# A change to a kernel

A Trainium2 kernel in raw Bass. Each change is traced through the code before it is run; then its result is given, and at the end why.

## The inputs

From the reference program:

~~~python
kernel_name = 'mk_adaln_d1_jaxref_r4_d2d41f'
~~~

The reference program's inputs, by name, type and shape:

~~~text
L0_attn_X: float32 [4, 512, 512]
L0_attn_W_in: float32 [512, 1536]
L0_attn_b_in: float32 [1536]
L0_attn_W_out: float32 [512, 512]
L0_attn_b_out: float32 [512]
L0_attn_gamma: float32 [512]
L0_attn_beta: float32 [512]
L0_ffn_W_up: float32 [512, 512]
L0_ffn_W_down: float32 [512, 512]
L0_ffn_W_gate: float32 [8, 512]
L0_ffn_W_expert: float32 [512, 512]
L0_c: float32 [4, 512]
L0_wmod: float32 [512, 3072]
~~~

## The kernel

This version passes the check below. Parts that the changes do not touch are left out, as marked.

~~~python
import concourse.bass as bass
from concourse import mybir
from contextlib import ExitStack
P = 128
B, S, D = 4, 512, 512
NT = S // P
NC = D // P
ROT = D // 4
NE = 8
NCOMP = 6
EPS = 1e-5
MIN_GATE = 0.25
IDENTITY_WEIGHT = 0.5
COL_GAMMA, COL_BETA, COL_BQ, COL_C, COL_WG = 0, NC, 2 * NC, 3 * NC, 3 * NC + NC * B
COLS = COL_WG + NC * NE
WK, WV, WQ, WO = range(4)
WUP, WEXP, WDOWN = WK, WV, WQ
KV_BANKS = ((0, 1), (2, 3))
Q_BANKS = (4, 5, 0, 1)
O_BANKS = (2, 3, 4, 5)
U_BANKS = (4, 5)
E_BANKS = (0, 1, 2, 3)
D_BANKS = (4, 5)
T_BANKS = (6, 7)
SMALL_BANK = 7
def build(nc, X, cols, ident, rot, w, wmod, brow, out):
    f32 = mybir.dt.float32
    f32r = mybir.dt.float32r
    ALU = mybir.AluOpType
    ACT = mybir.ActivationFunctionType
    x_rows = X.rearrange("b (t p) d -> (b t) p d", p=P)
    out_rows = out.rearrange("b (t p) d -> (b t) p d", p=P)
    x_batch = X.rearrange("b (t p) d -> b p t d", p=P)
    out_batch = out.rearrange("b (t p) d -> b p t d", p=P)
    ROW_CA, ROW_SA, ROW_GA, ROW_GB = range(4)
    mod_rows = nc.dram_tensor("mod_rows", (4, B, D), f32, kind="Internal").ap()
    ctx = ExitStack()
    with ctx:
        def sb(name, shape, dt=f32):
            return ctx.enter_context(nc.sbuf_tensor(name, shape, dt))
        def sem(name):
            return ctx.enter_context(nc.semaphore(name))
        w_hi = sb("w_hi", [P, 4, NC, D], f32r)
        w_lo = sb("w_lo", [P, 4, NC, D], f32r)
# ... lines 45 to 48 left out
        g_hi = sb("g_hi", [P, NC, S], f32r)
        g_lo = sb("g_lo", [P, NC, S], f32r)
        xs = sb("xs", [P, B * NT * D])
# ... lines 52 to 55 left out
        gate_bc = sb("gate_bc", [P, B * D])
# ... lines 57 to 64 left out
        tmp = sb("tmp", [P, NT, D])
        es = kv[:, :, 0, :]
# ... lines 67 to 107 left out
        ps = ctx.enter_context(nc.psum_tensor("ps", [P, 8, 512], f32))
# ... lines 109 to 115 left out
        w_in = [sem(f"w_in{i}") for i in range(7)]
# ... lines 117 to 125 left out
        mod_ps = sem("mod_ps")
        mod_sb = sem("mod_sb")
        whi_k, whi_v = sem("whi_k"), sem("whi_v")
        whi = sem("whi")
        wlo = sem("wlo")
        wlo_k, wlo_v = sem("wlo_k"), sem("wlo_v")
        ident_in = sem("ident_in")
        g2_s = sem("g2_s")
        gate_out = sem("gate_out")
        lg_t = sem("lg_t")
        lg_ps2 = sem("lg_ps2")
        bc_ps = sem("bc_ps")
        afold = sem("afold")
# ... lines 139 to 152 left out
        q_ps, q_full, q_his, q_los = (sem(n) for n in ("q_ps", "q_full", "q_his", "q_los"))
        o_ps, o_y, x2_s = sem("o_ps"), sem("o_y"), sem("x2_s")
        lg_ps, lg_s, top_s, ex_s, rsum_s = (sem(n) for n in ("lg_ps", "lg_s", "top_s", "ex_s", "rsum_s"))
        lg_sum = sem("lg_sum")
        u_ps, u_his, u_los = (sem(n) for n in ("u_ps", "u_his", "u_los"))
        e_ps, es_s = sem("e_ps"), sem("es_s")
        d_ps, d_y, out_s = sem("d_ps"), sem("d_y"), sem("out_s")
        out_dma = sem("out_dma")
        block = ctx.enter_context(nc.Block())
        FREE_NSQ, FREE_RNM, FREE_ACC, FREE_O, FREE_DY = 4, 2, 1, NT, 4
        def wait(eng, s, v):
            if not (isinstance(v, int) and v <= 0):
                eng.wait_ge(s, v)
        def tok(b, t):
            return bass.ds((b * NT + t) * D, D)
        def x_slot(b):
            return xs[:, b * NT * D:(b + 1) * NT * D]
        def wait_apart(eng, s, v):
            eng.wait_ge(s, v)
            eng.sem_inc(waits_done, 1)
        N_CONST = 3 * 16
        W_ORDER = (WK, WV, WQ, WO, WUP, WEXP, WDOWN)
        w_raw = (stage[:, 0, :], stage[:, 1, :], x_slot(2), stage[:, 0, :], stage[:, 1, :], stage[:, 0, :], stage[:, 1, :])
        @block.sync
        def _(sp):
            sp.dma_start(col[:], cols).then_inc(col_in, 16)
            for k in range(NC):
                sp.dma_start(x_slot(2)[:, k * D:(k + 1) * D], wmod[1][:, k * D:(k + 1) * D]).then_inc(ca_w[k], 16)
# ... lines 181 to 183 left out
            sp.dma_start(x_slot(1), wmod[2]).then_inc(wm_in[2], 16)
            sp.dma_start(gate_bc[:], wmod[4]).then_inc(wm_in[4], 16)
            sp.dma_start(idn[:], ident).then_inc(ident_in, 16)
            sp.wait_ge(mod_ps, 1)
# ... lines 188 to 190 left out
            for k in range(NC):
                for i in range(2):
                    sp.dma_start(w_raw[i][:, k * D:(k + 1) * D], w[i][:, k * D:(k + 1) * D]).then_inc(wkv_in[k][i], 16)
            sp.wait_ge(mod_ps, 5)
            sp.dma_start(w_raw[2], w[2]).then_inc(w_in[2], 16)
            sp.wait_ge(mod_sb, 2)
            sp.dma_start(mod_rows[ROW_CA], rows[:, 0, :]).then_inc(row_out, 16)
# ... lines 198 to 204 left out
            def load_x(b):
                sp.wait_ge(x_in, b * 16)
                sp.dma_start(x_slot(b).rearrange("p (t d) -> p t d", t=NT), x_batch[b]).then_inc(x_in, 16)
            def load_modulation(b):
                sp.wait_ge(h1_s, b * NT)
                sp.dma_start(ca_bc[:], mod_rows[ROW_CA, bass.ds(b, 1), :].to_broadcast([P, D])).then_inc(ca_in, 16)
                sp.dma_start(sa_bc[:], mod_rows[ROW_SA, bass.ds(b, 1), :].to_broadcast([P, D])).then_inc(ca_in, 16)
# ... lines 212 to 216 left out
            sp.wait_ge(wlo_k, NC)
            sp.dma_start(w_raw[3], w[3]).then_inc(w_in[3], 16)
            sp.wait_ge(row_out, 32)
            load_modulation(1)
            sp.wait_ge(wlo, 1)
            load_x(2)
            sp.wait_ge(mod_ps, 6)
            load_x(3)
            sp.wait_ge(wlo_v, NC)
            sp.dma_start(w_raw[4], w[4]).then_inc(w_in[4], 16)
            with sp.Fori(2, B) as b:
                load_modulation(b)
            sp.wait_ge(wlo, 2)
            sp.dma_start(w_raw[5], w[5]).then_inc(w_in[5], 16)
            sp.wait_ge(wlo, 3)
            sp.dma_start(w_raw[6], w[6]).then_inc(w_in[6], 16)
            sp.wait_ge(o_y, B * NT + FREE_O)
            for b in range(B):
                sp.dma_start(gate_bc[:, b * D:(b + 1) * D],
                             mod_rows[ROW_GB, b:b + 1, :].to_broadcast([P, D])).then_inc(gb_in, 16)
            with sp.Fori(0, B * NT) as i:
                sp.wait_ge(out_s, i + 1)
                sp.dma_start(out_rows[bass.ds(i, 1)].rearrange("o p d -> (o p) d"),
                             xs[:, bass.ds(i * D, D)]).then_inc(out_dma, 16)
            sp.wait_ge(out_dma, B * NT * 16)
        @block.gpsimd
        def _(pool):
            def power(dst, src, n, s):
                nc.gpsimd.tensor_tensor(dst, src, expo[:, 0:n], ALU.pow).then_inc(s, 1)
            def rstd_x(g):
                pool.wait_ge(xve_s, g + 1)
                power(xrs[:], xve[:], NT, xrs_s)
            def rstd_h(g, t0, n):
                pool.wait_ge(hve_s, g * NT + t0 + n)
                wait(pool, z_s, g * NT)
                nc.gpsimd.tensor_tensor(hrs[:, t0:t0 + n], hve[:, t0:t0 + n], expo[:, 0:n], ALU.pow).then_inc(hrs_s, n)
            def low_k(k):
                pool.wait_ge(whi_k, k + 1)
                nc.gpsimd.tensor_tensor(w_lo[:, WK, k, :], w_raw[0][:, k * D:(k + 1) * D],
                                        w_hi[:, WK, k, :].bitcast(f32), ALU.subtract).then_inc(wlo_k, 1)
            def weight(b, t):
                pool.wait_ge(nsq_s, (b * NT + t) * 2 + 2 + FREE_NSQ)
                power(rnm[:, t % 2, :], nsq[:, t % 2, :], 2, rnm_s)
                pool.wait_ge(rnm_s, b * NT + t + 1 + FREE_RNM)
                nc.gpsimd.tensor_tensor(wgt[:, t % 2:t % 2 + 1], rnm[:, t % 2, 0:1], rnm[:, t % 2, 1:2],
                                        ALU.mult).then_inc(wgt_s, 1)
            def residual(g, t):
                base = (g * NT + t) * 3
                h = h1[:, t * D:(t + 1) * D]
                pool.wait_ge(z_s, g * NT + t + 1)
                nc.gpsimd.tensor_tensor(h, h, bo_bc[:], ALU.add).then_inc(r_s, 1)
                wait_apart(pool, r_s, base + 1)
                nc.gpsimd.tensor_tensor(h, h, gate_bc[:, bass.ds(g * D, D)], ALU.mult).then_inc(r_s, 1)
                wait_apart(pool, r_s, base + 2)
                nc.gpsimd.tensor_tensor(xs[:, tok(g, t)], xs[:, tok(g, t)], h, ALU.add).then_inc(r_s, 1)
            def attention_out(b, t):
                wait_apart(pool, o_y, b * NT + t + 1 + FREE_O)
                if t == 0:
                    wait_apart(pool, r_s, (b * NT + NT) * 3)
                nc.gpsimd.tensor_tensor(xs[:, tok(b, t)], xs[:, tok(b, t)], tmp[:, t, :], ALU.add).then_inc(x2_s, 1)
            def scale_rows(g, t):
                pool.wait_ge(xn_s, g * NT + t + 1)
                pool.wait_ge(r_s, ((g - 1) * NT + t + 1) * 3)
                if t == 0:
                    pool.wait_ge(ca_in, g * 32)
                nc.gpsimd.tensor_tensor(h1[:, t * D:(t + 1) * D], z[:, t, :], ca_bc[:], ALU.mult).then_inc(scaled_s, 1)
            def attention(b, last):
                weight(b, 0)
                residual(b, 1)
                weight(b, 1)
                residual(b, 2)
                rstd_h(b + 1, 0, NT) if last else rstd_x(b + 1)
                weight(b, 2)
                residual(b, 3)
                weight(b, 3)
                if not last:
                    for t in range(NT):
                        scale_rows(b + 1, t)
                    rstd_h(b + 1, 0, 2)
                    rstd_h(b + 1, 2, 2)
                    residual(b + 1, 0)
                for t in range(NT):
                    attention_out(b, t)
# ... lines 300 to 311 left out
            attention(B - 1, True)
            def ffn_out(b, t):
                n = b * NT + t
                wait_apart(pool, d_y, n * 2 + 2 + FREE_DY)
                nc.gpsimd.tensor_tensor(xs[:, tok(b, t)], xs[:, tok(b, t)], tmp[:, t, :], ALU.add).then_inc(out_s, 1)
            with pool.Fori(0, B - 1) as b:
                rstd_h(b + B + 1, 0, NT)
                for t in range(NT):
                    ffn_out(b, t)
            for t in range(NT):
                ffn_out(B - 1, t)
        @block.scalar
        def _(act):
            def split_hi(i):
                act.wait_ge(w_in[i], 16)
                if i == 4:
                    act.wait_ge(kv_ps, B * NT)
                if i == 6:
                    act.wait_ge(q_ps, B * NC)
                nc.scalar.activation(w_hi[:, W_ORDER[i]].rearrange("p k n -> p (k n)"), w_raw[i], ACT.Copy).then_inc(whi, 1)
            def norm_sums(b, t):
                act.wait_ge(kv_sb, b * NT + t + 1)
                act.wait_ge(rnm_s, b * NT + t - 1 + FREE_RNM)
                for i in range(2):
                    act.wait_ge(nsq_s, (b * NT + t) * 2 + i + FREE_NSQ)
                    nc.scalar.activation(sqj[:], kv[:, t % 2, i, :], ACT.Square,
                                         accum_out=nsq[:, t % 2, i:i + 1]).then_inc(nsq_s, 1)
            def split_hi_k(k):
                act.wait_ge(wkv_in[k][0], 16)
                nc.scalar.activation(w_hi[:, WK, k, :], w_raw[0][:, k * D:(k + 1) * D], ACT.Copy).then_inc(whi_k, 1)
            def normalise_x(g, t0, n):
                act.wait_ge(xnm_s, g + 1)
                wait(act, t_ps, g * NC)
                for t in range(t0, t0 + n):
                    nc.scalar.activation(z[:, t, :], xs[:, tok(g, t)], ACT.Identity, bias=xnm[:, t:t + 1],
                                         scale=xrs[:, t:t + 1]).then_inc(xn_s, 1)
            def normalise(g, t0, n):
                act.wait_ge(hnm_s, g * NT + t0 + n)
                if t0 == 0:
                    wait(act, t_ps, g * NC)
                for t in range(t0, t0 + n):
                    src = h1[:, t * D:(t + 1) * D] if first_ln(g) else xs[:, tok(g_off(g), t)]
                    nc.scalar.activation(z[:, t, :], src, ACT.Identity, bias=hnm[:, t:t + 1],
                                         scale=hrs[:, t:t + 1]).then_inc(z_s, 1)
            def t_evac(g, c, ffn, after_q=False):
                n = g * NC + c
                act.wait_ge(t_ps, n + 1)
                if after_q and c < 2:
                    act.wait_ge(q_los, n - 1)
                else:
                    wait(act, t_los, n - 1)
                if ffn:
                    j = bass.ds((g - B) * NC + c, 1)
                    scale, bias = cb_col[:, j], sb_col[:, j]
                else:
                    scale, bias = col[:, COL_GAMMA + c:COL_GAMMA + c + 1], col[:, COL_BETA + c:COL_BETA + c + 1]
                nc.scalar.activation(full[:, c % 2, :], ps[:, T_BANKS[c % 2], :], ACT.Identity,
                                     bias=bias, scale=scale).then_inc(t_full, 1)
                act.wait_ge(t_full, n + 1)
                nc.scalar.activation(t_hi[:, c, :], full[:, c % 2, :], ACT.Copy).then_inc(t_his, 1)
            def q_evac(b, c):
                n = b * NC + c
                act.wait_ge(q_ps, n + 1)
                if c == 0:
                    act.wait_ge(ab_sb, b + 1)
# ... lines 377 to 381 left out
                                     bias=ab_col[:, c:c + 1], scale=a_col[:, c:c + 1]).then_inc(q_full, 1)
                act.wait_ge(q_full, n + 1)
                nc.scalar.activation(g_hi[:, c, :], full[:, c % 2, :], ACT.Copy).then_inc(q_his, 1)
            def u_evac(b, c):
                act.wait_ge(u_ps, b * NC + c + 1)
                nc.scalar.activation(g_hi[:, c, :], ps[:, U_BANKS[c % 2], :], ACT.Relu).then_inc(u_his, 1)
            def e_evac(b, t):
                act.wait_ge(e_ps, b * NT + t + 1)
                if t == 0:
                    act.wait_ge(rsum_s, b + 1)
                act.wait_ge(d_y, (b * NT + t - 2) * 2 + 1 + FREE_DY)
                nc.scalar.activation(es[:, t % 2, :], ps[:, E_BANKS[t], :], ACT.Copy,
                                     scale=rsum[:, t:t + 1]).then_inc(es_s, 1)
            def attention(b, last):
                state["first"] = not last
                for t in range(NT):
                    if isinstance(b, int) and b == 0 and t == 2:
                        split_hi(3)
                    norm_sums(b, t)
                    if t >= 2:
                        if last:
                            normalise(b + 1, t * 2 - 4, 2)
                        else:
                            normalise_x(b + 1, t * 2 - 4, 2)
                if last:
                    split_hi(4)
                    split_hi(5)
                for c in range(NC):
                    q_evac(b, c)
                if not last:
                    normalise(b + 1, 0, 2)
                    normalise(b + 1, 2, 2)
                for c in range(NC):
                    if c == 0:
                        act.wait_ge(q_ps, b * NC + NC)
                    t_evac(b + 1, c, last, after_q=True)
            state = {"first": True}
            def first_ln(g):
                return state["first"]
            def g_off(g):
                return g - B
# ... lines 423 to 442 left out
            def ffn(b, last):
                act.wait_ge(lg_ps, b + 1)
                nc.scalar.activation(lgt[:], ps[0:2 * NE, SMALL_BANK, :], ACT.Copy).then_inc(lg_t, 1)
                for c in range(NC):
                    u_evac(b, c)
                    if c == 1:
                        act.wait_ge(top_s, b * 5 + 5)
                        nc.scalar.activation(tex[:], tdif[:], ACT.Exp).then_inc(ex_s, 1)
                if not last:
                    normalise(b + B + 1, 0, NT)
                for c in range(NC):
                    if not last:
                        if c == 0:
                            act.wait_ge(e_ps, b * NT + NT)
                        t_evac(b + B + 1, c, True)
                    if c % 2 or last:
                        e_evac(b, c // 2 if not last else c)
                if not last:
                    e_evac(b, 2)
                    e_evac(b, 3)
            state["first"] = False
            with act.Fori(0, B - 1) as b:
                ffn(b, False)
            ffn(B - 1, True)
        @block.vector
        def _(dve):
            v = nc.vector
            def split_lo(i):
                dve.wait_ge(whi, i - 1)
                if i == 4:
                    dve.wait_ge(kv_ps, B * NT)
                r = W_ORDER[i]
                v.tensor_tensor(w_lo[:, r].rearrange("p k n -> p (k n)"), w_raw[i],
                                w_hi[:, r].rearrange("p k n -> p (k n)").bitcast(f32), ALU.subtract).then_inc(wlo, 1)
            def x_stats(g, t0, n):
                if t0 == 0:
                    dve.wait_ge(x_in, g * 16 + 16)
                for t in range(t0, t0 + n):
                    v.bn_stats(xst[:, t, :], xs[:, tok(g, t)]).then_inc(xst_s, 1)
            def x_aggr(g):
                for t in range(NT):
                    wait_apart(dve, xst_s, g * NT + t + 1)
                    v.bn_aggr(xmv[:, t, :], xst[:, t, :]).then_inc(xmv_s, 1)
                dve.wait_ge(xmv_s, g * NT + NT)
                v.tensor_scalar(xve[:], xmv[:, :, 1], EPS, None, ALU.add).then_inc(xve_s, 1)
            def x_shift(g):
                dve.wait_ge(xrs_s, g + 1)
                v.scalar_tensor_tensor(xnm[:], xmv[:, :, 0], -1.0, xrs[:], ALU.mult, ALU.mult).then_inc(xnm_s, 1)
            def h_row(g, t):
                n = g * NT + t
                h = h1[:, t * D:(t + 1) * D]
                if isinstance(g, int) and g == 0:
                    dve.wait_ge(scaled0_s, t + 1)
                    v.tensor_tensor(h, h, ps[:, 3, :], ALU.add).then_inc(h1_s, 1)
                else:
                    dve.wait_ge(scaled_s, n + 1 - NT)
                    v.tensor_tensor(h, h, sa_bc[:], ALU.add).then_inc(h1_s, 1)
            def h_stats(g, t):
                dve.wait_ge(h1_s, g * NT + t + 1)
                v.bn_stats(hst[:, t, :], h1[:, t * D:(t + 1) * D]).then_inc(hst_s, 1)
            def x2_rows(g, t):
                if t == 0:
                    wait_apart(dve, x2_s, (g - B + 1) * NT)
                v.bn_stats(hst[:, t, :], xs[:, tok(g - B, t)]).then_inc(hst_s, 1)
            def h_aggr(g, t0, n):
                for t in range(t0, t0 + n):
                    wait_apart(dve, hst_s, g * NT + t + 1)
                    v.bn_aggr(hmv[:, t, :], hst[:, t, :]).then_inc(hmv_s, 1)
                dve.wait_ge(hmv_s, g * NT + t0 + n)
                v.tensor_scalar(hve[:, t0:t0 + n], hmv[:, t0:t0 + n, 1], EPS, None, ALU.add).then_inc(hve_s, n)
            def h_shift(g, t0, n):
                dve.wait_ge(hrs_s, g * NT + t0 + n)
                v.scalar_tensor_tensor(hnm[:, t0:t0 + n], hmv[:, t0:t0 + n, 0], -1.0, hrs[:, t0:t0 + n],
                                       ALU.mult, ALU.mult).then_inc(hnm_s, n)
            def t_split(g, c):
                dve.wait_ge(t_his, g * NC + c + 1)
                v.tensor_tensor(t_lo[:, c, :], full[:, c % 2, :], t_hi[:, c, :].bitcast(f32),
                                ALU.subtract).then_inc(t_los, 1)
            def kv_rows(b, t):
                n = b * NT + t
                pair = KV_BANKS[t % 2]
                dve.wait_ge(kv_ps, n + 1)
                dve.wait_ge(nsq_s, (n - 1) * 2 + FREE_NSQ)
                v.tensor_tensor(kv[:, t % 2], ps[:, pair[0]:pair[0] + 2, :], bkv_bc[:], ALU.add).then_inc(kv_sb, 1)
            def kv_products(b, t):
                n = b * NT + t
                k, val = kv[:, t % 2, 0, :], kv[:, t % 2, 1, :]
                dve.wait_ge(kv_sb, n + 1)
                v.tensor_tensor(cross[:, 0:ROT], k[:, 0:ROT], val[:, ROT:2 * ROT], ALU.mult).then_inc(kcross, 1)
                v.tensor_tensor(cross[:, ROT:2 * ROT], k[:, ROT:2 * ROT], val[:, 0:ROT], ALU.mult).then_inc(kcross, 1)
                dve.wait_ge(kacc, n + FREE_ACC)
# ... lines 534 to 540 left out
                v.tensor_tensor(prod[:, D:D + 2 * ROT], prod[:, D:D + 2 * ROT], rot_sb[:, t, :],
                                ALU.mult).then_inc(krot, 1)
            def kv_sum(b, t):
                n = b * NT + t
                dve.wait_ge(krot, n * 3 + 3)
                dve.wait_ge(wgt_s, n + 1)
                if t == 0:
                    v.tensor_scalar(acc[:], prod[:], wgt[:, 0:1], None, ALU.mult).then_inc(kacc, 1)
                else:
                    dve.wait_ge(kacc, n + FREE_ACC)
                    v.scalar_tensor_tensor(acc[:], prod[:], wgt[:, t % 2:t % 2 + 1], acc[:],
                                           ALU.mult, ALU.add).then_inc(kacc, 1)
            def a_pairs(b):
                dve.wait_ge(kacc, b * NT + NT + FREE_ACC)
                blocks = acc[:].rearrange("p (g i r) -> p g i r", g=3, i=2)
                v.tensor_tensor(fold[:], blocks[:, 0:3:2, 0, :], blocks[:, 0:3:2, 1, :], ALU.add).then_inc(afold, 1)
                dve.wait_ge(afold, b * 3 + 1)
                v.tensor_tensor(pair[:, 0, :], fold[:, 0, :], fold[:, 1, :], ALU.add).then_inc(afold, 1)
                v.tensor_tensor(pair[:, 1, :], fold[:, 0, :], fold[:, 1, :], ALU.subtract).then_inc(afold, 1)
            def a_evac(b):
                dve.wait_ge(a_ps, b + 1)
                v.tensor_scalar(a_col[:], ps[:, SMALL_BANK, 0:NC], 1.0 - IDENTITY_WEIGHT, IDENTITY_WEIGHT,
                                ALU.mult, ALU.add).then_inc(a_sb, 1)
                dve.wait_ge(a_sb, b + 1)
                v.tensor_tensor(ab_col[:], a_col[:], col[:, COL_BQ:COL_BQ + NC], ALU.mult).then_inc(ab_sb, 1)
            def q_split(b, c):
                dve.wait_ge(q_his, b * NC + c + 1)
                v.tensor_tensor(g_lo[:, c, :], full[:, c % 2, :], g_hi[:, c, :].bitcast(f32),
                                ALU.subtract).then_inc(q_los, 1)
            def o_evac(b, t):
                n = b * NT + t
                dve.wait_ge(o_ps, n + 1)
                v.tensor_tensor(tmp[:, t, :], ps[:, O_BANKS[t], :], gate_bc[:, bass.ds(b * D, D)],
                                ALU.mult).then_inc(o_y, 1)
            def attention(b, last):
                for t in range(NT):
                    kv_rows(b, t)
                    if t > 0:
                        kv_sum(b, t - 1)
                    kv_products(b, t)
                    if t < 2 and not last:
                        x_stats(b + 1, 2 * t, 2)
                        if t == 1:
                            x_aggr(b + 1)
                    elif t < 2:
                        x2_rows(B, 2 * t)
                        x2_rows(B, 2 * t + 1)
                        if t == 1:
                            h_aggr(B, 0, NT)
                    elif t == 2 and last:
                        h_shift(B, 0, NT)
                    elif t == 2:
                        x_shift(b + 1)
                    if isinstance(b, int) and b == 0 and t == 2:
                        split_lo(3)
                kv_sum(b, NT - 1)
                a_pairs(b)
                if last:
                    a_evac(b)
                    q_split(b, 0)
                    q_split(b, 1)
                    split_lo(4)
                    q_split(b, 2)
                    q_split(b, 3)
                    split_lo(5)
                else:
                    dve.wait_ge(ca_in, b * 32 + 32)
                    h_row(b + 1, 0)
                    h_row(b + 1, 1)
                    a_evac(b)
                    h_stats(b + 1, 0)
                    h_stats(b + 1, 1)
                    q_split(b, 0)
                    h_aggr(b + 1, 0, 2)
                    h_row(b + 1, 2)
                    q_split(b, 1)
                    h_shift(b + 1, 0, 2)
                    h_row(b + 1, 3)
                    h_stats(b + 1, 2)
                    q_split(b, 2)
                    h_stats(b + 1, 3)
                    h_aggr(b + 1, 2, 2)
                    q_split(b, 3)
                    h_shift(b + 1, 2, 2)
                for c in range(NC):
                    t_split(b + 1, c)
                for t in range(NT):
                    o_evac(b, t)
# ... lines 629 to 634 left out
            dve.wait_ge(c_exp, 1)
            v.tensor_scalar(sc_t[:, 1, :], sc_t[:, 0, :], 1.0, None, ALU.add).then_inc(c_steps, 1)
            dve.wait_ge(c_steps, 1)
            v.reciprocal(sc_t[:, 2, :], sc_t[:, 1, :]).then_inc(c_steps, 1)
            dve.wait_ge(c_steps, 2)
            v.tensor_tensor(sc[:], sc_t[:, 2, :], col[:, COL_C:COL_C + NC * B], ALU.mult).then_inc(c_steps, 1)
            dve.wait_ge(wg_hi_s, 1)
            v.tensor_tensor(wg_r[:, :, NE:2 * NE], col[:, COL_WG:COLS].rearrange("p (k e) -> p k e", k=NC),
                            wg_r[:, :, 0:NE].bitcast(f32), ALU.subtract).then_inc(c_steps, 1)
            x_stats(0, 0, NT)
            x_aggr(0)
            dve.wait_ge(mod_ps, 1)
            v.tensor_scalar(rows[:, 0, :], ps[0:B, 0, :], 1.0, None, ALU.add).then_inc(mod_sb, 1)
            x_shift(0)
            dve.wait_ge(mod_ps, 2)
            v.tensor_copy(rows[:, 1, :], ps[0:B, 1, :]).then_inc(mod_sb, 1)
            def scale_row0(t):
                dve.wait_ge(bc_ps, 1)
                dve.wait_ge(xn_s, t + 1)
                v.tensor_tensor(h1[:, t * D:(t + 1) * D], z[:, t, :], ps[:, 2, :], ALU.mult).then_inc(scaled0_s, 1)
            scale_row0(0)
            scale_row0(1)
# ... lines 657 to 671 left out
            v.tensor_scalar(cb_col[:].rearrange("p (b c) -> p c b", c=NC),
                            ps[:, 0, 0:NC * B].rearrange("p (c b) -> p c b", c=NC), 1.0, None, ALU.add).then_inc(mod_sb, 1)
            h_shift(0, 2, 2)
            def split_v(k):
                raw, hi = w_raw[1][:, k * D:(k + 1) * D], w_hi[:, WV, k, :]
                dve.wait_ge(wkv_in[k][1], 16)
                v.tensor_copy(hi, raw).then_inc(whi_v, 1)
                dve.wait_ge(whi_v, k + 1)
                v.tensor_tensor(w_lo[:, WV, k, :], raw, hi.bitcast(f32), ALU.subtract).then_inc(wlo_v, 1)
            split_v(0)
            dve.wait_ge(g2_s, 1)
            v.tensor_scalar(sign, ps[0:B, 4:6, :], 0.0, 0.5, ALU.is_ge, ALU.subtract).then_inc(mod_sb, 1)
            dve.wait_ge(mod_sb, 4)
            v.scalar_tensor_tensor(gate_rows, gate_abs, 2 * MIN_GATE, sign, ALU.max, ALU.mult).then_inc(mod_sb, 1)
            t_split(0, 0)
            dve.wait_ge(mod_ps, 6)
            v.tensor_copy(sb_col[:].rearrange("p (b c) -> p c b", c=NC),
                          ps[:, 1, 0:NC * B].rearrange("p (c b) -> p c b", c=NC)).then_inc(mod_sb, 1)
            for c in range(1, NC):
                split_v(c)
                t_split(0, c)
            split_lo(2)
            dve.wait_ge(const_in, N_CONST)
            dve.wait_ge(row_out, 32)
            attention(0, False)
# ... lines 697 to 700 left out
            def routing(b):
                dve.wait_ge(lg_ps2, b + 1)
                v.tensor_copy(lg2[:], ps[:, SMALL_BANK, 0:NT * 2 * NE].rearrange("p (t e) -> p t e", t=NT)).then_inc(lg_s, 1)
                dve.wait_ge(lg_s, b * 2 + 1)
                v.tensor_tensor(lg[:], lg2[:, :, 0:NE], lg2[:, :, NE:2 * NE], ALU.add).then_inc(lg_s, 1)
                wait_apart(dve, lg_s, b * 2 + 2)
                for t in range(NT):
                    v.max(top8[:, t, :], lg[:, t, :]).then_inc(top_s, 1)
                dve.wait_ge(top_s, b * 5 + 4)
                v.tensor_tensor(tdif[:], top8[:, :, 0:2], top8[:, :, 0:1].to_broadcast([P, NT, 2]),
                                ALU.subtract).then_inc(top_s, 1)
            def routing_sum(b):
                dve.wait_ge(ex_s, b + 1)
                v.tensor_tensor(tsum[:], tex[:, :, 0], tex[:, :, 1], ALU.add).then_inc(lg_sum, 1)
                dve.wait_ge(lg_sum, b * 3 + 1)
                v.reciprocal(trec[:], tsum[:]).then_inc(lg_sum, 1)
                dve.wait_ge(lg_sum, b * 3 + 2)
                v.tensor_tensor(trw[:], tex[:], trec[:].rearrange("p (t o) -> p t o", o=1).to_broadcast([P, NT, 2]),
                                ALU.mult).then_inc(lg_sum, 1)
                dve.wait_ge(lg_sum, b * 3 + 3)
                v.tensor_tensor(rsum[:], trw[:, :, 0], trw[:, :, 1], ALU.add).then_inc(rsum_s, 1)
            def u_split(b, c):
                dve.wait_ge(u_his, b * NC + c + 1)
                v.scalar_tensor_tensor(g_lo[:, c, :], ps[:, U_BANKS[c % 2], :], 0.0, g_hi[:, c, :].bitcast(f32),
                                       ALU.max, ALU.subtract).then_inc(u_los, 1)
            def d_evac(b, t, last):
                n = b * NT + t
                y = tmp[:, t, :]
                dve.wait_ge(d_ps, n + 1)
                dve.wait_ge(es_s, n + 1)
                if last:
                    dve.wait_ge(out_s, n - 3)
                v.tensor_tensor(y, ps[:, D_BANKS[t % 2], :], es[:, t % 2, :], ALU.add).then_inc(d_y, 1)
                dve.wait_ge(d_y, n * 2 + 1 + FREE_DY)
                v.tensor_tensor(y, y, gate_bc[:, bass.ds(b * D, D)], ALU.mult).then_inc(d_y, 1)
            def ffn(b, last):
                for c in range(NC):
                    u_split(b, c)
                    if c == 0:
                        routing(b)
                    if not last:
                        x2_rows(b + B + 1, c)
                    if c == 1:
                        routing_sum(b)
                if not last:
                    h_aggr(b + B + 1, 0, NT)
                    h_shift(b + B + 1, 0, NT)
                dve.wait_ge(gb_in, B * 16)
                for c in range(NC):
                    if not last:
                        t_split(b + B + 1, c)
                    if c % 2 or last:
                        d_evac(b, c // 2 if not last else c, last)
                if not last:
                    d_evac(b, 2, last)
                    d_evac(b, 3, last)
            with dve.Fori(0, B - 1) as b:
                ffn(b, False)
            ffn(B - 1, True)
        @block.tensor
        def _(pe):
            mm = nc.tensor.matmul
            def three(dst, l_hi, l_lo, r_hi, r_lo, start, stop):
                mm(dst, l_hi, r_hi, start=start, stop=False)
                mm(dst, l_hi, r_lo, start=False, stop=False)
                return mm(dst, l_lo, r_hi, start=False, stop=stop)
            def mod_row(bank, src, sems):
                for k in range(NC):
                    pe.wait_ge(sems[k % len(sems)], 16)
                    last = mm(ps[0:B, bank, :], sc[:, k * B:(k + 1) * B], src[:, k * D:(k + 1) * D],
                              start=(k == 0), stop=(k == NC - 1))
                last.then_inc(mod_ps, 1)
            def mod_col(bank, src, s):
                pe.wait_ge(s, 16)
                for c in range(NC):
                    for k in range(NC):
                        last = mm(ps[:, bank, c * B:(c + 1) * B], src[:, k * D + c * P:k * D + (c + 1) * P],
                                  sc[:, k * B:(k + 1) * B], start=(k == 0), stop=(k == NC - 1))
                last.then_inc(mod_ps, 1)
            def transposes(g, c):
                if c == 0:
                    pe.wait_ge(z_s, g * NT + NT)
                wait(pe, t_full, g * NC + c - 1)
                for t in range(NT):
                    last = nc.tensor.transpose(ps[:, T_BANKS[c % 2], t * P:(t + 1) * P], z[:, t, c * P:(c + 1) * P], idn[:])
                last.then_inc(t_ps, 1)
# ... lines 787 to 795 left out
                    lo, hi = t_lo[:, k, t * P:(t + 1) * P], t_hi[:, k, t * P:(t + 1) * P]
                    for bank, r, split in zip(banks, (WK, WV), (wlo_k, wlo_v)):
                        if t == 0:
                            pe.wait_ge(split, k + 1)
                        last = three(ps[:, bank, :], hi, lo, w_hi[:, r, k, :], w_lo[:, r, k, :], k == 0, k == NC - 1)
                last.then_inc(kv_ps, 1)
            def feature_chunk(bank, r, c, s):
                for k in range(NC):
                    last = three(ps[:, bank, :], w_hi[:, r, k, c * P:(c + 1) * P], w_lo[:, r, k, c * P:(c + 1) * P],
                                 t_hi[:, k, :], t_lo[:, k, :], k == 0, k == NC - 1)
                last.then_inc(s, 1)
            def a_sums(b):
                pe.wait_ge(afold, b * 3 + 3)
                a = ps[:, SMALL_BANK, :]
                mm(a[:, 0:1], pair[:, 0, :], half[:, 1:2], start=True, stop=True)
                mm(a[:, 1:2], pair[:, 1, :], half[:, 1:2], start=True, stop=True)
                mm(a[:, 2:3], acc[:, 2 * P:3 * P], half[:, 0:1], start=True, stop=True)
                mm(a[:, 3:4], acc[:, 3 * P:4 * P], half[:, 0:1], start=True, stop=True).then_inc(a_ps, 1)
            def attention(b, last):
                for t in range(NT):
                    kv_tile(b, t)
                for c in range(NC):
                    if c == 2:
                        pe.wait_ge(kv_sb, b * NT + 3)
                    if c == 3:
                        a_sums(b)
                    if c == 0:
                        pe.wait_ge(wlo, 1)
                        pe.wait_ge(t_los, b * NC + NC)
                        pe.wait_ge(o_y, b * NT + FREE_O)
                    feature_chunk(Q_BANKS[c], WQ, c, q_ps)
                for c in range(NC):
                    pe.wait_ge(q_los, b * NC + c + 1)
                    for t in range(NT):
                        if c == 0 and t == 0:
                            pe.wait_ge(kv_sb, b * NT + NT)
                            pe.wait_ge(wlo, 2)
                        if c == 0 and t == 3:
                            pe.wait_ge(q_los, b * NC + 2)
                        done = three(ps[:, O_BANKS[t], :], g_hi[:, c, t * P:(t + 1) * P], g_lo[:, c, t * P:(t + 1) * P],
                                     w_hi[:, WO, c, :], w_lo[:, WO, c, :], c == 0, c == NC - 1)
                        if c == NC - 1:
                            done.then_inc(o_ps, 1)
                    if last:
                        if c == 0:
                            transposes(b + 1, 0)
                        if c < NC - 1:
                            transposes(b + 1, c + 1)
                    elif c == 2:
                        transposes(b + 1, 0)
                        transposes(b + 1, 1)
                    elif c == 3:
                        transposes(b + 1, 2)
                        transposes(b + 1, 3)
# ... lines 850 to 868 left out
            def ffn(b, last):
                pe.wait_ge(t_los, (b + B) * NC + NC)
                for k in range(NC):
                    mm(ps[0:2 * NE, SMALL_BANK, :], wg_r[:, k, :], t_hi[:, k, :], start=(k == 0), stop=False)
                    done = mm(ps[0:NE, SMALL_BANK, :], wg_r[:, k, 0:NE], t_lo[:, k, :], start=False, stop=(k == NC - 1))
                done.then_inc(lg_ps, 1)
                pe.wait_ge(wlo, 3)
                for c in range(NC):
                    if c < 2:
                        pe.wait_ge(o_y, B * NT - 1 + c + FREE_O)
                        pe.wait_ge(d_y, (b * NT + c - 2) * 2 + 1 + FREE_DY)
                    else:
                        pe.wait_ge(u_los, b * NC + c - 1)
                    feature_chunk(U_BANKS[c % 2], WUP, c, u_ps)
                    if c == 0:
                        wait_apart(pe, lg_t, b + 1)
                        for t in range(NT):
                            done = nc.tensor.transpose(ps[:, SMALL_BANK, t * 2 * NE:(t + 1) * 2 * NE],
                                                       lgt[:, t * P:(t + 1) * P], idn[0:2 * NE, 0:2 * NE])
                        done.then_inc(lg_ps2, 1)
                pe.wait_ge(wlo, 4)
                for t in range(NT):
                    for k in range(NC):
                        done = three(ps[:, E_BANKS[t], :], t_hi[:, k, t * P:(t + 1) * P], t_lo[:, k, t * P:(t + 1) * P],
                                     w_hi[:, WEXP, k, :], w_lo[:, WEXP, k, :], k == 0, k == NC - 1)
                    done.then_inc(e_ps, 1)
                if not last:
                    pe.wait_ge(lg_s, b * 2 + 1)
                    transposes(b + B + 1, 0)
                    transposes(b + B + 1, 1)
                for t in range(NT):
                    if t < 2:
                        pe.wait_ge(u_los, b * NC + NC)
                        pe.wait_ge(wlo, 5)
                    else:
                        pe.wait_ge(d_y, (b * NT + t - 2) * 2 + 1 + FREE_DY)
                    for k in range(NC):
                        done = three(ps[:, D_BANKS[t % 2], :], g_hi[:, k, t * P:(t + 1) * P], g_lo[:, k, t * P:(t + 1) * P],
                                     w_hi[:, WDOWN, k, :], w_lo[:, WDOWN, k, :], k == 0, k == NC - 1)
                    done.then_inc(d_ps, 1)
                    if t == 0 and not last:
                        transposes(b + B + 1, 2)
                        transposes(b + B + 1, 3)
            with pe.Fori(0, B - 1) as b:
                ffn(b, False)
# ... lines 914 to 919 left out
    def chunks(m):
        return np.ascontiguousarray(m.reshape(NC, P, -1).transpose(1, 0, 2).reshape(P, -1))
    w_in = a["L0_attn_W_in"].reshape(D, 3, D)[:, :, perm]
# ... lines 923 to 941 left out
def kernel(**inputs):
# ... lines 943 to 947 left out
    args = {k: nc.dram_tensor(f"in_{k}", v.shape, mybir.dt.from_np(v.dtype), kind="ExternalInput").ap()
            for k, v in arrays.items()}
    out = nc.dram_tensor("out_0", (B, S, D), mybir.dt.float32, kind="ExternalOutput").ap()
# ... lines 951 to 954 left out
~~~

## The check

Each version is built for the chip and then run in the instruction-level simulator with its race detector on. The run must end, and the outputs must be finite and agree with the reference within bounds. A version can fail by a data race, a semaphore race, a deadlock, NaN or inf, wrong values, a read of memory that it has not written, or a refusal by the build. The simulator fills memory that was never written with NaN and refuses most reads of bytes that still belong to an earlier tile.

## Change 1, to the kernel above

~~~diff
--- before.py
+++ after.py
@@ -129,6 +129,7 @@
         whi = sem("whi")
         wlo = sem("wlo")
         wlo_k, wlo_v = sem("wlo_k"), sem("wlo_v")
+        wlo_out = sem("wlo_out")
         ident_in = sem("ident_in")
         g2_s = sem("g2_s")
         gate_out = sem("gate_out")
@@ -157,6 +158,8 @@
         u_ps, u_his, u_los = (sem(n) for n in ("u_ps", "u_his", "u_los"))
         e_ps, es_s = sem("e_ps"), sem("es_s")
         d_ps, d_y, out_s = sem("d_ps"), sem("d_y"), sem("out_s")
+        eg_s = sem("eg_s")
+        last_out = sem("last_out")
         out_dma = sem("out_dma")
         block = ctx.enter_context(nc.Block())
         FREE_NSQ, FREE_RNM, FREE_ACC, FREE_O, FREE_DY = 4, 2, 1, NT, 4
@@ -171,6 +174,8 @@
             eng.wait_ge(s, v)
             eng.sem_inc(waits_done, 1)
         N_CONST = 3 * 16
+        HALF = D // 2
+        LAST_PARTS = [(0, slice(0, D), 4), (1, slice(0, D), 5), (2, slice(0, D), 6), (3, slice(0, HALF), 7), (3, slice(HALF, D), 4)]
         W_ORDER = (WK, WV, WQ, WO, WUP, WEXP, WDOWN)
         w_raw = (stage[:, 0, :], stage[:, 1, :], x_slot(2), stage[:, 0, :], stage[:, 1, :], stage[:, 0, :], stage[:, 1, :])
         @block.sync
@@ -226,19 +231,22 @@
             sp.dma_start(w_raw[4], w[4]).then_inc(w_in[4], 16)
             with sp.Fori(2, B) as b:
                 load_modulation(b)
+            sp.wait_ge(wlo_out, NC)
+            sp.dma_start(w_raw[5], w[5]).then_inc(w_in[5], 16)
             sp.wait_ge(wlo, 2)
-            sp.dma_start(w_raw[5], w[5]).then_inc(w_in[5], 16)
-            sp.wait_ge(wlo, 3)
             sp.dma_start(w_raw[6], w[6]).then_inc(w_in[6], 16)
             sp.wait_ge(o_y, B * NT + FREE_O)
             for b in range(B):
                 sp.dma_start(gate_bc[:, b * D:(b + 1) * D],
                              mod_rows[ROW_GB, b:b + 1, :].to_broadcast([P, D])).then_inc(gb_in, 16)
-            with sp.Fori(0, B * NT) as i:
+            with sp.Fori(0, (B - 1) * NT) as i:
                 sp.wait_ge(out_s, i + 1)
                 sp.dma_start(out_rows[bass.ds(i, 1)].rearrange("o p d -> (o p) d"),
                              xs[:, bass.ds(i * D, D)]).then_inc(out_dma, 16)
-            sp.wait_ge(out_dma, B * NT * 16)
+            for i, (t, part, _) in enumerate(LAST_PARTS):
+                sp.wait_ge(last_out, i + 1)
+                sp.dma_start(out_rows[(B - 1) * NT + t][:, part], xs[:, tok(B - 1, t)][:, part]).then_inc(out_dma, 16)
+            sp.wait_ge(out_dma, ((B - 1) * NT + len(LAST_PARTS)) * 16)
         @block.gpsimd
         def _(pool):
             def power(dst, src, n, s):
@@ -284,8 +292,8 @@
                 weight(b, 0)
                 residual(b, 1)
                 weight(b, 1)
+                rstd_h(b + 1, 0, NT) if last else rstd_x(b + 1)
                 residual(b, 2)
-                rstd_h(b + 1, 0, NT) if last else rstd_x(b + 1)
                 weight(b, 2)
                 residual(b, 3)
                 weight(b, 3)
@@ -318,8 +326,6 @@
                 rstd_h(b + B + 1, 0, NT)
                 for t in range(NT):
                     ffn_out(b, t)
-            for t in range(NT):
-                ffn_out(B - 1, t)
         @block.scalar
         def _(act):
             def split_hi(i):
@@ -385,11 +391,14 @@
             def u_evac(b, c):
                 act.wait_ge(u_ps, b * NC + c + 1)
                 nc.scalar.activation(g_hi[:, c, :], ps[:, U_BANKS[c % 2], :], ACT.Relu).then_inc(u_his, 1)
-            def e_evac(b, t):
+            def e_evac(b, t, last):
                 act.wait_ge(e_ps, b * NT + t + 1)
                 if t == 0:
                     act.wait_ge(rsum_s, b + 1)
-                act.wait_ge(d_y, (b * NT + t - 2) * 2 + 1 + FREE_DY)
+                if last and t >= 2:
+                    act.wait_ge(eg_s, 2 * (t - 2) + 2)
+                else:
+                    act.wait_ge(d_y, (b * NT + t - 2) * 2 + 1 + FREE_DY)
                 nc.scalar.activation(es[:, t % 2, :], ps[:, E_BANKS[t], :], ACT.Copy,
                                      scale=rsum[:, t:t + 1]).then_inc(es_s, 1)
             def attention(b, last):
@@ -456,10 +465,10 @@
                             act.wait_ge(e_ps, b * NT + NT)
                         t_evac(b + B + 1, c, True)
                     if c % 2 or last:
-                        e_evac(b, c // 2 if not last else c)
+                        e_evac(b, c // 2 if not last else c, last)
                 if not last:
-                    e_evac(b, 2)
-                    e_evac(b, 3)
+                    e_evac(b, 2, last)
+                    e_evac(b, 3, last)
             state["first"] = False
             with act.Fori(0, B - 1) as b:
                 ffn(b, False)
@@ -474,6 +483,10 @@
                 r = W_ORDER[i]
                 v.tensor_tensor(w_lo[:, r].rearrange("p k n -> p (k n)"), w_raw[i],
                                 w_hi[:, r].rearrange("p k n -> p (k n)").bitcast(f32), ALU.subtract).then_inc(wlo, 1)
+            def split_lo_out(k):
+                dve.wait_ge(whi, 2)
+                v.tensor_tensor(w_lo[:, WO, k, :], w_raw[3][:, k * D:(k + 1) * D],
+                                w_hi[:, WO, k, :].bitcast(f32), ALU.subtract).then_inc(wlo_out, 1)
             def x_stats(g, t0, n):
                 if t0 == 0:
                     dve.wait_ge(x_in, g * 16 + 16)
@@ -592,7 +605,8 @@
                     elif t == 2:
                         x_shift(b + 1)
                     if isinstance(b, int) and b == 0 and t == 2:
-                        split_lo(3)
+                        split_lo_out(0)
+                        split_lo_out(1)
                 kv_sum(b, NT - 1)
                 a_pairs(b)
                 if last:
@@ -611,9 +625,13 @@
                     h_stats(b + 1, 0)
                     h_stats(b + 1, 1)
                     q_split(b, 0)
+                    if isinstance(b, int) and b == 0:
+                        split_lo_out(2)
                     h_aggr(b + 1, 0, 2)
                     h_row(b + 1, 2)
                     q_split(b, 1)
+                    if isinstance(b, int) and b == 0:
+                        split_lo_out(3)
                     h_shift(b + 1, 0, 2)
                     h_row(b + 1, 3)
                     h_stats(b + 1, 2)
@@ -684,10 +702,12 @@
             dve.wait_ge(mod_sb, 4)
             v.scalar_tensor_tensor(gate_rows, gate_abs, 2 * MIN_GATE, sign, ALU.max, ALU.mult).then_inc(mod_sb, 1)
             t_split(0, 0)
+            split_v(1)
             dve.wait_ge(mod_ps, 6)
             v.tensor_copy(sb_col[:].rearrange("p (b c) -> p c b", c=NC),
                           ps[:, 1, 0:NC * B].rearrange("p (c b) -> p c b", c=NC)).then_inc(mod_sb, 1)
-            for c in range(1, NC):
+            t_split(0, 1)
+            for c in range(2, NC):
                 split_v(c)
                 t_split(0, c)
             split_lo(2)
@@ -723,13 +743,25 @@
                 dve.wait_ge(u_his, b * NC + c + 1)
                 v.scalar_tensor_tensor(g_lo[:, c, :], ps[:, U_BANKS[c % 2], :], 0.0, g_hi[:, c, :].bitcast(f32),
                                        ALU.max, ALU.subtract).then_inc(u_los, 1)
-            def d_evac(b, t, last):
+            def add_experts(t):
+                n = (B - 1) * NT + t
+                e, x = es[:, t % 2, :], xs[:, tok(B - 1, t)]
+                dve.wait_ge(es_s, n + 1)
+                v.tensor_tensor(e, e, gate_bc[:, (B - 1) * D:], ALU.mult).then_inc(eg_s, 1)
+                dve.wait_ge(eg_s, 2 * t + 1)
+                v.tensor_tensor(x, x, e, ALU.add).then_inc(eg_s, 1)
+            def d_evac_last(i):
+                t, part, bank = LAST_PARTS[i]
+                y, x = tmp[:, t, part], xs[:, tok(B - 1, t)][:, part]
+                dve.wait_ge(d_ps, (B - 1) * NT + i + 1)
+                v.tensor_tensor(y, ps[:, bank, part], gate_bc[:, (B - 1) * D:][:, part], ALU.mult).then_inc(d_y, 1)
+                dve.wait_ge(d_y, (B - 1) * NT * 2 + i + 1 + FREE_DY)
+                v.tensor_tensor(x, x, y, ALU.add).then_inc(last_out, 1)
+            def d_evac(b, t):
                 n = b * NT + t
                 y = tmp[:, t, :]
                 dve.wait_ge(d_ps, n + 1)
                 dve.wait_ge(es_s, n + 1)
-                if last:
-                    dve.wait_ge(out_s, n - 3)
                 v.tensor_tensor(y, ps[:, D_BANKS[t % 2], :], es[:, t % 2, :], ALU.add).then_inc(d_y, 1)
                 dve.wait_ge(d_y, n * 2 + 1 + FREE_DY)
                 v.tensor_tensor(y, y, gate_bc[:, bass.ds(b * D, D)], ALU.mult).then_inc(d_y, 1)
@@ -749,11 +781,17 @@
                 for c in range(NC):
                     if not last:
                         t_split(b + B + 1, c)
-                    if c % 2 or last:
-                        d_evac(b, c // 2 if not last else c, last)
+                        if c % 2:
+                            d_evac(b, c // 2)
+                    else:
+                        add_experts(c)
                 if not last:
-                    d_evac(b, 2, last)
-                    d_evac(b, 3, last)
+                    d_evac(b, 2)
+                    d_evac(b, 3)
+                else:
+                    dve.wait_ge(out_s, (B - 1) * NT)
+                    for i in range(len(LAST_PARTS)):
+                        d_evac_last(i)
             with dve.Fori(0, B - 1) as b:
                 ffn(b, False)
             ffn(B - 1, True)
@@ -799,11 +837,12 @@
                             pe.wait_ge(split, k + 1)
                         last = three(ps[:, bank, :], hi, lo, w_hi[:, r, k, :], w_lo[:, r, k, :], k == 0, k == NC - 1)
                 last.then_inc(kv_ps, 1)
-            def feature_chunk(bank, r, c, s):
-                for k in range(NC):
+            def feature_chunk(bank, r, c, s, ks=range(NC)):
+                for k in ks:
                     last = three(ps[:, bank, :], w_hi[:, r, k, c * P:(c + 1) * P], w_lo[:, r, k, c * P:(c + 1) * P],
                                  t_hi[:, k, :], t_lo[:, k, :], k == 0, k == NC - 1)
-                last.then_inc(s, 1)
+                if k == NC - 1:
+                    last.then_inc(s, 1)
             def a_sums(b):
                 pe.wait_ge(afold, b * 3 + 3)
                 a = ps[:, SMALL_BANK, :]
@@ -817,19 +856,22 @@
                 for c in range(NC):
                     if c == 2:
                         pe.wait_ge(kv_sb, b * NT + 3)
-                    if c == 3:
-                        a_sums(b)
                     if c == 0:
                         pe.wait_ge(wlo, 1)
                         pe.wait_ge(t_los, b * NC + NC)
                         pe.wait_ge(o_y, b * NT + FREE_O)
-                    feature_chunk(Q_BANKS[c], WQ, c, q_ps)
+                    if c == 2:
+                        feature_chunk(Q_BANKS[c], WQ, c, q_ps, range(NC - 1))
+                        a_sums(b)
+                        feature_chunk(Q_BANKS[c], WQ, c, q_ps, range(NC - 1, NC))
+                    else:
+                        feature_chunk(Q_BANKS[c], WQ, c, q_ps)
                 for c in range(NC):
                     pe.wait_ge(q_los, b * NC + c + 1)
+                    pe.wait_ge(wlo_out, c + 1)
                     for t in range(NT):
                         if c == 0 and t == 0:
                             pe.wait_ge(kv_sb, b * NT + NT)
-                            pe.wait_ge(wlo, 2)
                         if c == 0 and t == 3:
                             pe.wait_ge(q_los, b * NC + 2)
                         done = three(ps[:, O_BANKS[t], :], g_hi[:, c, t * P:(t + 1) * P], g_lo[:, c, t * P:(t + 1) * P],
@@ -872,7 +914,7 @@
                     mm(ps[0:2 * NE, SMALL_BANK, :], wg_r[:, k, :], t_hi[:, k, :], start=(k == 0), stop=False)
                     done = mm(ps[0:NE, SMALL_BANK, :], wg_r[:, k, 0:NE], t_lo[:, k, :], start=False, stop=(k == NC - 1))
                 done.then_inc(lg_ps, 1)
-                pe.wait_ge(wlo, 3)
+                pe.wait_ge(wlo, 2)
                 for c in range(NC):
                     if c < 2:
                         pe.wait_ge(o_y, B * NT - 1 + c + FREE_O)
@@ -886,7 +928,7 @@
                             done = nc.tensor.transpose(ps[:, SMALL_BANK, t * 2 * NE:(t + 1) * 2 * NE],
                                                        lgt[:, t * P:(t + 1) * P], idn[0:2 * NE, 0:2 * NE])
                         done.then_inc(lg_ps2, 1)
-                pe.wait_ge(wlo, 4)
+                pe.wait_ge(wlo, 3)
                 for t in range(NT):
                     for k in range(NC):
                         done = three(ps[:, E_BANKS[t], :], t_hi[:, k, t * P:(t + 1) * P], t_lo[:, k, t * P:(t + 1) * P],
@@ -896,15 +938,18 @@
                     pe.wait_ge(lg_s, b * 2 + 1)
                     transposes(b + B + 1, 0)
                     transposes(b + B + 1, 1)
-                for t in range(NT):
-                    if t < 2:
+                whole = [(t, slice(0, D), D_BANKS[t % 2]) for t in range(NT)]
+                for i, (t, part, bank) in enumerate(LAST_PARTS if last else whole):
+                    if i < 2:
                         pe.wait_ge(u_los, b * NC + NC)
-                        pe.wait_ge(wlo, 5)
-                    else:
+                        pe.wait_ge(wlo, 4)
+                    elif not last:
                         pe.wait_ge(d_y, (b * NT + t - 2) * 2 + 1 + FREE_DY)
+                    elif i == 4:
+                        pe.wait_ge(d_y, b * NT * 2 + 1 + FREE_DY)
                     for k in range(NC):
-                        done = three(ps[:, D_BANKS[t % 2], :], g_hi[:, k, t * P:(t + 1) * P], g_lo[:, k, t * P:(t + 1) * P],
-                                     w_hi[:, WDOWN, k, :], w_lo[:, WDOWN, k, :], k == 0, k == NC - 1)
+                        done = three(ps[:, bank, part], g_hi[:, k, t * P:(t + 1) * P], g_lo[:, k, t * P:(t + 1) * P],
+                                     w_hi[:, WDOWN, k, part], w_lo[:, WDOWN, k, part], k == 0, k == NC - 1)
                     done.then_inc(d_ps, 1)
                     if t == 0 and not last:
                         transposes(b + B + 1, 2)
~~~

### Trace

1. Hunks in order.
- New semaphores `wlo_out`, `eg_s`, `last_out`; constants `HALF` = 256 and `LAST_PARTS` (tile, columns, bank), with banks 4, 5, 6, 7, 4.
- SP: `w[5]` into stage 0 waits `wlo_out` 4; `w[6]` into stage 1 waits `wlo` 2; output loop covers 12 tiles, then five DMAs behind `last_out`.
- Pool: `rstd_*` before `residual(b, 2)`; last `ffn_out` loop removed.
- Scalar: `e_evac` takes `last`, waits `eg_s` for t>=2.
- Vector: `split_lo(3)` becomes four `split_lo_out(k)`; `split_v(1)` moves above the `sb_col` copy; `add_experts` and `d_evac_last` are new.
- Tensor: `feature_chunk` takes `ks`; `a_sums` moves inside Q chunk 2; `wlo` thresholds renumbered; down projection walks `LAST_PARTS`.

2. `wlo` renumbering. `split_lo(i)` is used for 2, 4, 5, 6, giving `wlo` 1, 2, 3, 4. Q waits 1, up 2, experts 3, down 4; each matches its weight. `whi` is untouched: index 3 gives 2, and `split_lo_out` waits `whi` 2. `split_lo(4)` waits `whi` 3, as before. The `split_lo(6)` call lies in left-out lines; its effect is forecast only from the printed down wait and the old value 5.

3. Stage reuse. Stage 0 holds `w_raw[3]`, read by `split_hi(3)` and by four `split_lo_out`. SP waits `wlo_out` 4, and each of those follows `whi` 2, so both readers are done. Stage 1 holds `w_raw[4]`; `wlo` 2 follows `split_lo(4)`, which waited `whi` 3. Does `w[5]` arrive in time for `split_hi(5)` in the last batch? `wlo_out` 4 is reached in batch 0, after `q_split(0, 1)`. No cycle.

4. O weights. For batch 0 the tensor engine at c=0 waits `q_los` 1 and `wlo_out` 1; at c=2 `wlo_out` 3, raised after `q_split(0, 0)`; at c=3 `wlo_out` 4, raised after `q_split(0, 1)`. Vector waits nothing from O before these. The high half is covered since Vector waited `whi` 2 before every increment. Later batches find 4 already.

5. Split Q chunk. First call ks = 0,1,2: k=0 starts bank 0, the final k is 2, so no increment. Then `a_sums` starts groups in bank 7. Second call k=3: start False, stop True, increments `q_ps`. The Trainium skill, under PSUM, states that a starting matmul clears bits only in its own 2 KiB bank, so bank 0's sum survives bank 7's starts. Bank 7's transposes for this batch were evacuated before `t_los` b*4+4, waited at c=0.

6. Could the earlier `a_sums` hang? It waits `afold` b*3+3, from `a_pairs`, after `kv_sum(b, 3)`. That needs `wgt_s` and the products. Scalar runs all `norm_sums` before `q_evac`; Pool's `weight` needs `nsq_s`. None needs Q chunk 2. Bank 7 is read by `a_evac`; the next transposes into it follow `q_los` b*4+1, whose `q_evac` c=0 waits `ab_sb`. Closed.

7. Pool move. Non-last: `rstd_x(b+1)` waits `xve_s` b+2, from `x_aggr(b+1)` at Vector t=1. Before that, Vector needs `kv_sum(b, 0)` with `wgt_s` of tile 0, already issued by Pool. Who still reads `xrs`? At b=0 Pool's last `z_s` wait before it is now 2 instead of 3; normalisation of rows 2 and 3 also read `xrs`. Yet Vector's printed `scale_row0` waits `xn_s` t+1; only its first two calls are printed, but `h_shift(0, 2, 2)` precedes attention and needs rows 2 and 3 through `scaled0_s`, so `xve_s` 2 comes after all four. For b>=1, `scale_rows` waited `xn_s`.
Last: `rstd_h(4, 0, 4)` waits `hve_s` 20 and `z_s` 16. `h_aggr(B, 0, NT)` is at Vector t=1 and needs `x2_s` 4, from batch 0. No need of `residual(3, 2)`.

8. Startup. `split_v(1)` waits `wkv_in[1][1]`, whose DMA SP issues before `mod_ps` 5. Could bank 1 be overwritten by K/V before the `sb_col` read? The first V matmul needs `wlo_v` 1, which is from `split_v(0)` and stood before the copy in both orders. `wlo_v` 2 therefore never guarded the bank's first write. `t_split(0, 1)` still follows the copy. The `kv_tile` wait lines are left out; the move changes nothing about its first write.

9. Last FFN, experts. Old `d_y` after batch 2 is 4 + 24 = 28. `e_evac` t=0 waits 25, t=1 waits 27: readers of `es` slots 0 and 1 are done. t=2 waits `eg_s` 2, t=3 waits 4. `add_experts(0)` gives 1 then 2, `add_experts(1)` 3 then 4. Each `eg_s` even value means slot read finished. Vector waits `es_s` 13..16, Scalar delivers 13, 14, then 15 after 2. No cycle.

10. Is `xs` of batch 3 free to be written by Vector? Its writer `attention_out(3, t)` is covered by `x2_rows(7, 0)`, waiting `x2_s` 16. Scalar's reads in `normalise(7, 0, NT)` precede the transposes, which wait `z_s` 32; Vector's `t_split(7, c)` follows them. Pool no longer writes these rows, and SP's 12-tile loop stays below them.

11. Down parts on the tensor engine. `d_ps` becomes 13..17; `d_evac_last(i)` waits 12+i+1. i=0,1 wait `u_los` 16: banks 4 and 5 free. i=2, bank 6: last use was transposes of g=7, evacuated before `t_los` 32. i=3, bank 7: logits were transposed there and read by the `lg2` copy. No `lg_s` wait is printed for the last batch; does anything order it? `routing(3)` sits between `u_split` 0 and 1 and waits `lg_s` itself, so `u_los` 16 follows the copy. Closed.

12. i=4 reuses bank 4 and waits `d_y` 24+1+4 = 29, exactly the first multiply of `d_evac_last(0)`, which read the bank. Its add waits 29 too, i=1 waits 30, i=4 waits 33; five increments reach 33. Half tiles match: `ps[:, 7, 0:256]` and `ps[:, 4, 256:512]` are both written and read with the same `part`.

13. `tmp` reuse: Pool's `ffn_out(2, t)` reads it; Vector waits `out_s` 12 first, which is the final Pool count. Good.

14. Same-engine read of `x`. The skill's Vector page warns that the DRAIN after every op does not by itself make a same-engine read-after-write safe. `add_experts(3)` waits `eg_s` 7, covering tiles 0 to 2. Tile 3's add raises 8, never waited by Vector. `d_evac_last(3)` reads it. In between, Vector waits `d_y` 29..32 raised by later Vector instructions; the queue is strict FIFO, and that page says one intervening op removes the stale read. Several stand between. This leans on in-order completion, so it keeps a small risk.

15. Output: SP waits `last_out` 1..5, each raised by the add on those columns. Total (12+5)*16 = 272 matches 17 DMAs. Both halves of tile 15 are stored. Operands are PSUM plus SBUF on Vector and two SBUF inputs from partition 0: legal. The arithmetic is (down + expert) * gate, distributed over two adds; values agree within rounding.

16. Forecast: no fault found. The riskiest access is the write of bank 7 by part 3, closed by `pe.wait_ge(u_los, b * NC + NC)`; next is tile 3's `x`, closed by the later `d_y` waits. Remaining doubt lies with left-out `wlo` users and detector strictness.

Verdict before the run: it passes the check (chance of passing: 85 in 100).

### Result

The version passed the check.

## Why change 1 passed

A near version failed with a data race:

~~~text
PsumBankConflict: PSUM bank conflict (core 0): DVE READ(ps) and the earlier PE WRITE(ps) both use PSUM bank 5, partitions 0-31, and nothing orders them: the earlier instruction is PE instruction #1598 and engine DVE is only synchronized with PE instructions through #1586.
Prior Instruction I-3146 :  PE Matmult out=[dt.float32@ps_set+2816:[[4096, 128], [1, 256]]] in=[dt.float32r@w_hi_set+5888:[[8192, 128], [1, 256]], dt.float32r@g_lo_set+1920:[[2048, 128], [1, 128]]] start_tensor_calc=False stop_tensor_calc=True tile_size=(128, 128) tile_position=(0, 0)  update:S[d_ps]++1
[cut]
~~~

From that version to this one (the hunks that bear on the fault; one other is left out):

~~~diff
--- before.py
+++ after.py
@@ -175,5 +175,6 @@
             eng.sem_inc(waits_done, 1)
         N_CONST = 3 * 16
-        LAST_PARTS = [(t, slice(0, D)) for t in range(NT - 1)] + [(NT - 1, slice(0, D // 2)), (NT - 1, slice(D // 2, D))]
+        HALF = D // 2
+        LAST_PARTS = [(0, slice(0, D), 4), (1, slice(0, D), 5), (2, slice(0, D), 6), (3, slice(0, HALF), 7), (3, slice(HALF, D), 4)]
         W_ORDER = (WK, WV, WQ, WO, WUP, WEXP, WDOWN)
         w_raw = (stage[:, 0, :], stage[:, 1, :], x_slot(2), stage[:, 0, :], stage[:, 1, :], stage[:, 0, :], stage[:, 1, :])
@@ -751,8 +752,8 @@
                 v.tensor_tensor(x, x, e, ALU.add).then_inc(eg_s, 1)
             def d_evac_last(i):
-                t, part = LAST_PARTS[i]
+                t, part, bank = LAST_PARTS[i]
                 y, x = tmp[:, t, part], xs[:, tok(B - 1, t)][:, part]
                 dve.wait_ge(d_ps, (B - 1) * NT + i + 1)
-                v.tensor_tensor(y, ps[:, D_BANKS[t % 2], part], gate_bc[:, (B - 1) * D:][:, part], ALU.mult).then_inc(d_y, 1)
+                v.tensor_tensor(y, ps[:, bank, part], gate_bc[:, (B - 1) * D:][:, part], ALU.mult).then_inc(d_y, 1)
                 dve.wait_ge(d_y, (B - 1) * NT * 2 + i + 1 + FREE_DY)
                 v.tensor_tensor(x, x, y, ALU.add).then_inc(last_out, 1)
@@ -938,14 +939,15 @@
                     transposes(b + B + 1, 0)
                     transposes(b + B + 1, 1)
-                for t, part in LAST_PARTS if last else [(t, slice(0, D)) for t in range(NT)]:
-                    if t < 2:
+                whole = [(t, slice(0, D), D_BANKS[t % 2]) for t in range(NT)]
+                for i, (t, part, bank) in enumerate(LAST_PARTS if last else whole):
+                    if i < 2:
                         pe.wait_ge(u_los, b * NC + NC)
                         pe.wait_ge(wlo, 4)
-                    elif last:
-                        pe.wait_ge(d_y, b * NT * 2 + t - 1 + FREE_DY)
-                    else:
+                    elif not last:
                         pe.wait_ge(d_y, (b * NT + t - 2) * 2 + 1 + FREE_DY)
+                    elif i == 4:
+                        pe.wait_ge(d_y, b * NT * 2 + 1 + FREE_DY)
                     for k in range(NC):
-                        done = three(ps[:, D_BANKS[t % 2], part], g_hi[:, k, t * P:(t + 1) * P], g_lo[:, k, t * P:(t + 1) * P],
+                        done = three(ps[:, bank, part], g_hi[:, k, t * P:(t + 1) * P], g_lo[:, k, t * P:(t + 1) * P],
                                      w_hi[:, WDOWN, k, part], w_lo[:, WDOWN, k, part], k == 0, k == NC - 1)
                     done.then_inc(d_ps, 1)
~~~

The easiest place to break is the split of output tile 3, where the tensor engine fills the second half while Vector reads the first. Here `LAST_PARTS` gives the halves banks 7 and 4. Part 4 reuses bank 4 behind `pe.wait_ge(d_y, b * NT * 2 + 1 + FREE_DY)`, value 29, which the multiply of `d_evac_last(0)` raises after reading that bank. Bank 7 is free because `u_los` 16 follows Vector's `lg2` copy.

In the near version both halves used `D_BANKS[t % 2]`, bank 5. The named write starts at `ps_set+2816`, which is 5*512+256: the second half. Its final matmul increments `d_ps` to 17. Vector is synchronized through #1586, twelve matmuls before #1598, and one part is 4*3 = 12 matmuls. The read is therefore likely the first-half multiply of `d_evac_last(3)`, which waits `d_ps` 16. The tensor engine had waited only `d_y` 30, raised by `d_evac_last(1)`.

The deciding rule comes from the message and the Trainium skill's PSUM page: two engines must be ordered by bank and 32-partition quadrant, and disjoint columns do not help. The page reports a hardware error and wrong reads for such overlaps; the near version on a chip is not run.

The trace in hindsight. The forecast was right. Steps 11 and 12 decided it: they take each part's bank to its last reader and recount `d_y` 29 for the reuse of bank 4. They do not remark that two halves in one bank would collide despite separate columns, which is what the near run shows. Step 2 left the `split_lo(6)` call unseen, step 8 left the `kv_tile` waits unseen, and step 7 inferred rows 2 and 3 from the printed `h_shift(0, 2, 2)`; the pass settles these for the simulator only. Step 14's doubt over tile 3's `x` also passed the detector: Vector waits `d_y` 29..32, raised by its own later instructions, before that read.

To carry over. When a PSUM output tile is split by columns so that one half is evacuated while the other is computed, check that the halves lie in different banks or that the second write waits for the first read. For each reused bank, match the awaited count to the instruction that last read it.
